# Reordering the work on each pair of tiles: the first tile's flips ahead of the small-table lookups, and the MLP moved later in the loop

A Trainium2 kernel in raw Bass, reviewed for correctness before it was run.

## The reference

~~~python
import numpy as np
import jax
import jax.numpy as jnp
def _softmax(x, axis=-1):
    return jax.nn.softmax(x, axis=axis)
def _gelu(x):
    return jax.nn.gelu(x, approximate=True)
def _silu(x):
    return jax.nn.silu(x)
def _sigmoid(x):
    return jax.nn.sigmoid(x)
def _layernorm(x, axis=-1, eps=1e-05):
    m = jnp.mean(x, axis=axis, keepdims=True)
    v = jnp.var(x, axis=axis, keepdims=True)
    return (x - m) / jnp.sqrt(v + eps)
def _scatter_add(tgt, idx, src, axis=0):
    return tgt.at[idx].add(src)
def _segment_sum(src, seg, n):
    return jax.ops.segment_sum(src, seg, n)
kernel_name = 'mk_dlrm_tower_d1_rec_r8_7f3dee'
def setup_inputs(seed: int=0):
    np.random.seed(seed)
    _w = jnp.asarray
    def _rec_inputs():
        import jax
        import jax.numpy as jnp
        _tk = jax.random.key(seed)
        ids = jnp.stack([jax.random.randint(jax.random.fold_in(_tk, 200 + f), (2048,), 0, v, jnp.int32) for f, v in enumerate([125000, 1000, 12500, 1000, 1000, 1250, 12500, 1250, 12500, 1000, 12500, 1000, 1250, 1250, 12500, 1250, 1250, 1000, 1000, 1250, 1250, 12500, 12500, 1250, 1250, 12500])], axis=1)
        tbl_0 = 0.05 * jax.random.normal(jax.random.fold_in(_tk, 500 + 0), (125000, 128), jnp.float32)
        tbl_1 = 0.05 * jax.random.normal(jax.random.fold_in(_tk, 500 + 1), (1000, 128), jnp.float32)
        tbl_2 = 0.05 * jax.random.normal(jax.random.fold_in(_tk, 500 + 2), (12500, 128), jnp.float32)
        tbl_3 = 0.05 * jax.random.normal(jax.random.fold_in(_tk, 500 + 3), (1000, 128), jnp.float32)
        tbl_4 = 0.05 * jax.random.normal(jax.random.fold_in(_tk, 500 + 4), (1000, 128), jnp.float32)
        tbl_5 = 0.05 * jax.random.normal(jax.random.fold_in(_tk, 500 + 5), (1250, 128), jnp.float32)
        tbl_6 = 0.05 * jax.random.normal(jax.random.fold_in(_tk, 500 + 6), (12500, 128), jnp.float32)
        tbl_7 = 0.05 * jax.random.normal(jax.random.fold_in(_tk, 500 + 7), (1250, 128), jnp.float32)
        tbl_8 = 0.05 * jax.random.normal(jax.random.fold_in(_tk, 500 + 8), (12500, 128), jnp.float32)
        tbl_9 = 0.05 * jax.random.normal(jax.random.fold_in(_tk, 500 + 9), (1000, 128), jnp.float32)
        tbl_10 = 0.05 * jax.random.normal(jax.random.fold_in(_tk, 500 + 10), (12500, 128), jnp.float32)
        tbl_11 = 0.05 * jax.random.normal(jax.random.fold_in(_tk, 500 + 11), (1000, 128), jnp.float32)
        tbl_12 = 0.05 * jax.random.normal(jax.random.fold_in(_tk, 500 + 12), (1250, 128), jnp.float32)
        tbl_13 = 0.05 * jax.random.normal(jax.random.fold_in(_tk, 500 + 13), (1250, 128), jnp.float32)
        tbl_14 = 0.05 * jax.random.normal(jax.random.fold_in(_tk, 500 + 14), (12500, 128), jnp.float32)
        tbl_15 = 0.05 * jax.random.normal(jax.random.fold_in(_tk, 500 + 15), (1250, 128), jnp.float32)
        tbl_16 = 0.05 * jax.random.normal(jax.random.fold_in(_tk, 500 + 16), (1250, 128), jnp.float32)
        tbl_17 = 0.05 * jax.random.normal(jax.random.fold_in(_tk, 500 + 17), (1000, 128), jnp.float32)
        tbl_18 = 0.05 * jax.random.normal(jax.random.fold_in(_tk, 500 + 18), (1000, 128), jnp.float32)
        tbl_19 = 0.05 * jax.random.normal(jax.random.fold_in(_tk, 500 + 19), (1250, 128), jnp.float32)
        tbl_20 = 0.05 * jax.random.normal(jax.random.fold_in(_tk, 500 + 20), (1250, 128), jnp.float32)
        tbl_21 = 0.05 * jax.random.normal(jax.random.fold_in(_tk, 500 + 21), (12500, 128), jnp.float32)
        tbl_22 = 0.05 * jax.random.normal(jax.random.fold_in(_tk, 500 + 22), (12500, 128), jnp.float32)
        tbl_23 = 0.05 * jax.random.normal(jax.random.fold_in(_tk, 500 + 23), (1250, 128), jnp.float32)
        tbl_24 = 0.05 * jax.random.normal(jax.random.fold_in(_tk, 500 + 24), (1250, 128), jnp.float32)
        tbl_25 = 0.05 * jax.random.normal(jax.random.fold_in(_tk, 500 + 25), (12500, 128), jnp.float32)
        _rk = jax.random.fold_in(_tk, 7)
        r_dense_features = -0.000292821 + 1.00034 * jax.random.normal(jax.random.fold_in(_rk, 101), (2048, 128), jnp.float32)
        W_top1 = 0.0405887 * jax.random.normal(jax.random.fold_in(_tk, 801), (607, 512), jnp.float32)
        W_top2 = 0.0441942 * jax.random.normal(jax.random.fold_in(_tk, 802), (512, 256), jnp.float32)
        W_top3 = 0.0625 * jax.random.normal(jax.random.fold_in(_tk, 803), (256, 1), jnp.float32)
        b_top1 = jnp.zeros((512,), jnp.float32)
        b_top2 = jnp.zeros((256,), jnp.float32)
        return (r_dense_features, ids, tbl_0, tbl_1, tbl_2, tbl_3, tbl_4, tbl_5, tbl_6, tbl_7, tbl_8, tbl_9, tbl_10, tbl_11, tbl_12, tbl_13, tbl_14, tbl_15, tbl_16, tbl_17, tbl_18, tbl_19, tbl_20, tbl_21, tbl_22, tbl_23, tbl_24, tbl_25, W_top1, b_top1, W_top2, b_top2, W_top3)
    r_dense_features, ids, tbl_0, tbl_1, tbl_2, tbl_3, tbl_4, tbl_5, tbl_6, tbl_7, tbl_8, tbl_9, tbl_10, tbl_11, tbl_12, tbl_13, tbl_14, tbl_15, tbl_16, tbl_17, tbl_18, tbl_19, tbl_20, tbl_21, tbl_22, tbl_23, tbl_24, tbl_25, W_top1, b_top1, W_top2, b_top2, W_top3 = _rec_inputs()
    def _L0_rec_setup():
        import jax, jax.numpy as jnp
        import numpy as np
        F = 26
        _TRIU_I, _TRIU_J = np.triu_indices(F + 1, k=1)
        key = jax.random.key(seed)
        k1, k2 = jax.random.split(key)
        B, D = (4096, 128)
        dense_features = jax.random.normal(k1, (B, D), dtype=jnp.float32)
        sparse_features = jax.random.normal(k2, (B, F, D), dtype=jnp.float32)
        return {'dense_features': dense_features, 'sparse_features': sparse_features}
    _L0_rec_all = _L0_rec_setup()
    _L0_rec_in = {k: v for k, v in _L0_rec_all.items() if k in ()}
    del _L0_rec_all
    return {'r_dense_features': r_dense_features, 'ids': ids, 'tbl_0': tbl_0, 'tbl_1': tbl_1, 'tbl_2': tbl_2, 'tbl_3': tbl_3, 'tbl_4': tbl_4, 'tbl_5': tbl_5, 'tbl_6': tbl_6, 'tbl_7': tbl_7, 'tbl_8': tbl_8, 'tbl_9': tbl_9, 'tbl_10': tbl_10, 'tbl_11': tbl_11, 'tbl_12': tbl_12, 'tbl_13': tbl_13, 'tbl_14': tbl_14, 'tbl_15': tbl_15, 'tbl_16': tbl_16, 'tbl_17': tbl_17, 'tbl_18': tbl_18, 'tbl_19': tbl_19, 'tbl_20': tbl_20, 'tbl_21': tbl_21, 'tbl_22': tbl_22, 'tbl_23': tbl_23, 'tbl_24': tbl_24, 'tbl_25': tbl_25, 'W_top1': W_top1, 'b_top1': b_top1, 'W_top2': W_top2, 'b_top2': b_top2, 'W_top3': W_top3}
def reference(r_dense_features, ids, tbl_0, tbl_1, tbl_2, tbl_3, tbl_4, tbl_5, tbl_6, tbl_7, tbl_8, tbl_9, tbl_10, tbl_11, tbl_12, tbl_13, tbl_14, tbl_15, tbl_16, tbl_17, tbl_18, tbl_19, tbl_20, tbl_21, tbl_22, tbl_23, tbl_24, tbl_25, W_top1, b_top1, W_top2, b_top2, W_top3):
    import jax
    import jax.numpy as jnp
    def _L0_rec_ref(dense_features, sparse_features):
        import jax, jax.numpy as jnp
        import numpy as np
        F = 26
        _TRIU_I, _TRIU_J = np.triu_indices(F + 1, k=1)
        combined = jnp.concatenate([dense_features[:, None, :], sparse_features], axis=1)
        interactions = jnp.einsum('bfd,bgd->bfg', combined, combined)
        interactions_flat = interactions[:, _TRIU_I, _TRIU_J]
        return jnp.concatenate([dense_features, interactions_flat], axis=1)
    e = jnp.stack([tbl_0[ids[:, 0]], tbl_1[ids[:, 1]], tbl_2[ids[:, 2]], tbl_3[ids[:, 3]], tbl_4[ids[:, 4]], tbl_5[ids[:, 5]], tbl_6[ids[:, 6]], tbl_7[ids[:, 7]], tbl_8[ids[:, 8]], tbl_9[ids[:, 9]], tbl_10[ids[:, 10]], tbl_11[ids[:, 11]], tbl_12[ids[:, 12]], tbl_13[ids[:, 13]], tbl_14[ids[:, 14]], tbl_15[ids[:, 15]], tbl_16[ids[:, 16]], tbl_17[ids[:, 17]], tbl_18[ids[:, 18]], tbl_19[ids[:, 19]], tbl_20[ids[:, 20]], tbl_21[ids[:, 21]], tbl_22[ids[:, 22]], tbl_23[ids[:, 23]], tbl_24[ids[:, 24]], tbl_25[ids[:, 25]]], axis=1)
    z = _L0_rec_ref(r_dense_features, e)
    z = z.reshape(z.shape[0], -1)
    h = jnp.concatenate([z, r_dense_features], axis=1)
    h = jnp.maximum(h @ W_top1 + b_top1, 0.0)
    h = jnp.maximum(h @ W_top2 + b_top2, 0.0)
    y = h @ W_top3
    return y
_drawn_inputs = setup_inputs
def setup_inputs(seed=0):
    import zlib
    import numpy as np
    out = dict(_drawn_inputs(seed))
    spreads = {'b_top1': (0.0, 0.1), 'b_top2': (0.0, 0.1)}
    factors = {}
    for name, (base, spread) in spreads.items():
        noise = np.random.default_rng([zlib.crc32(name.encode()), seed]).standard_normal(out[name].shape)
        drawn = base * np.exp(spread * noise) if base else spread * noise
        out[name] = jnp.asarray(drawn.astype(out[name].dtype))
    for name, factor in factors.items():
        out[name] = (out[name] * factor).astype(out[name].dtype)
    return out
~~~

## The kernel before

This version passed the check below.

~~~python
import concourse.bass as bass
from concourse import mybir
from contextlib import ExitStack
P = 128
TABLES = 26
F = TABLES + 1
HALF = F // 2
QUAD = 32
FEAT_PITCH = 28
GROUP = 4
LOOKED_UP = 8
GATHERED = F - LOOKED_UP
GROUPS = -(-GATHERED // GROUP)
LOOK_GROUPS = LOOKED_UP // 2
F_PER_CHUNK = 9
CHUNKS = F // F_PER_CHUNK
CHUNK = F_PER_CHUNK * HALF
G_EXT = F + HALF
BANK = 512
def pair_index(i, j):
    return i * F - i * (i + 1) // 2 + (j - i - 1)
def feature_order(table_rows):
    by_size = sorted(range(TABLES), key=lambda t: table_rows[t])
    small = sorted(by_size[:LOOKED_UP])
    return [t for t in range(TABLES) if t not in small] + small
def row_chunk(rows):
    return max(r for r in range(1, P + 1) if rows % r == 0)
def tower(nc, dense, ids, ids_in_pairs, row_numbers, tables, eye, w1_pairs, w1, b1, w2, b2, w3, out):
    fp32, fp32r, i32 = mybir.dt.float32, mybir.dt.float32r, mybir.dt.int32
    ALU = mybir.AluOpType
    ACT = mybir.ActivationFunctionType
    batch, H1, H2 = dense.shape[0], w1.shape[1], w2.shape[1]
    tiles = batch // P
    pairs = tiles // 2
    H1C, H2C = H1 // P, H2 // P
    PAIRS = F * (F - 1) // 2
    order = feature_order([t.shape[0] for t in tables])
    small = [tables[t] for t in order[GATHERED - 1:]]
    R = [row_chunk(t.shape[0]) for t in small]
    N_CHUNKS = [t.shape[0] // r for t, r in zip(small, R)]
    MAX_CHUNKS = max(N_CHUNKS)
    dense_v = dense.rearrange("(p t) d -> p t d", t=tiles)
    ids_v = ids.rearrange("(p t) f -> p t f", t=tiles)
    out_v = out.rearrange("(p t) o -> p (t o)", t=tiles)
    ctx = ExitStack()
    with ctx:
        def sb(name, shape, dt=fp32):
            return ctx.enter_context(nc.sbuf_tensor(name, shape, dt))
        def pb(name, shape):
            return ctx.enter_context(nc.psum_tensor(name, shape, fp32))
        def sem(name):
            return ctx.enter_context(nc.semaphore(name))
        idx = sb("idx", [P, 2, TABLES], i32)
        emb = sb("emb", [P, 2, GATHERED, P])
        raw = sb("raw", [P, 2, MAX_CHUNKS, P])
        hi = [sb(f"hi_{s}", [P, N_CHUNKS[s], P], fp32r) for s in range(LOOKED_UP)]
        lo = [sb(f"lo_{s}", [P, N_CHUNKS[s], P], fp32r) for s in range(LOOKED_UP)]
        row_no = sb("row_no", [P, LOOKED_UP, MAX_CHUNKS])
        id_cols = sb("id_cols", [P, LOOKED_UP, 2 * P], i32)
        marks = sb("marks", [P, 2, MAX_CHUNKS, 2 * P], fp32r)
        ident = sb("ident", [P, P])
        feats = sb("feats", [P, 2, P, FEAT_PITCH])
        dots = sb("dots", [P, G_EXT * QUAD])
        pair_dots = sb("pair_dots", [P, 2, F, HALF])
        xT = sb("xT", [P, CHUNKS + 1, 2, P])
        w1p_sb = sb("w1p_sb", [CHUNK, CHUNKS, H1])
        w1a_sb = sb("w1a_sb", [P, H1])
        w1b_sb = sb("w1b_sb", [P, H1])
        w1d_sb = sb("w1d_sb", [P, H1])
        w2_sb = sb("w2_sb", [P, H1C, H2])
        w3_sb = sb("w3_sb", [P, H2C])
        b1_sb = sb("b1_sb", [P, H1C])
        b2_sb = sb("b2_sb", [P, H2C])
        h1T = sb("h1T", [P, H1C, 2 * P])
        h2T = sb("h2T", [P, H2C, 2 * P])
        y_sb = sb("y_sb", [P, tiles])
        flip_ps = pb("flip_ps", [P, 2, GROUP, P])
        gram_ps = pb("gram_ps", [P, QUAD, QUAD])
        pairs_ps = pb("pairs_ps", [P, CHUNKS + 1, P])
        mlp_ps = pb("mlp_ps", [P, 2, BANK])
        s_ident = sem("ident_loaded")
        s_weights = sem("weights_loaded")
        s_raw = [sem(f"raw_table_loaded_{v}") for v in range(2)]
        s_rows = sem("row_numbers_loaded")
        s_cols = sem("id_columns_loaded")
        s_hi = sem("tables_hi")
        s_lo = sem("tables_lo")
        s_marked = sem("tables_marked")
        s_looked = sem("tables_looked_up")
        s_idx = [sem(f"idx_loaded_{u}") for u in range(2)]
        s_emb = [[sem(f"emb_{u}_{k}") for k in range(GROUPS)] for u in range(2)]
        s_dense = [sem(f"dense_loaded_{u}") for u in range(2)]
        s_free = sem("load_slots_free")
        s_open = sem("gather_slots_open")
        s_zeroed = sem("psum_zeroed")
        s_flip = sem("groups_flipped")
        s_kept = [sem("even_groups_kept"), sem("odd_groups_kept")]
        s_gram = sem("tiles_grammed")
        s_blocks = sem("dots_transposed")
        s_unroll = sem("tiles_unrolled")
        s_pairs = sem("tiles_paired")
        s_xT = sem("tiles_in_xT")
        s_w1d = sem("w1_dense_summed")
        s_mm = sem("mlp_products")
        s_act = sem("mlp_activations")
        s_out = sem("out_stored")
        block = ctx.enter_context(nc.Block())
        PER_PAIR = LOOK_GROUPS + 2 * GROUPS
        assert PER_PAIR % 2 == 0
        LOOK, TILE = 0, [LOOK_GROUPS, LOOK_GROUPS + GROUPS]
        def kept_before(i, m, bank):
            return PER_PAIR // 2 * i + (m + 1 - bank) // 2
        def features_in(k):
            return range(GROUP * k, min(GROUP * (k + 1), GATHERED))
        def tables_in(k):
            return [f for f in features_in(k) if f]
        STEPS = H1C + H2C + 1
        def once_then_loop(engine, body):
            body(0, True)
            with engine.Fori(1, pairs) as i:
                body(i, False)
        @block.sync
        def _(sp):
            def load_idx(i, u):
                sp.dma_start(idx[:, u:u + 1, :], ids_v[:, bass.ds(2 * i + u, 1), :]).then_inc(s_idx[u], 16)
            def load_dense(i, u):
                sp.dma_start(emb[:, u, 0:1, :], dense_v[:, bass.ds(2 * i + u, 1), :]).then_inc(s_dense[u], 16)
            def load_columns(i):
                sp.dma_start(id_cols[:, :, :], ids_in_pairs[bass.ds(i, 1), :, :].broadcast_to(
                    [P, LOOKED_UP, 2 * P])).then_inc(s_cols, 16)
            load_idx(0, 0)
            load_idx(0, 1)
            load_columns(0)
            sp.dma_start(row_no[:, :, :], row_numbers).then_inc(s_rows, 16)
            sp.dma_start(ident[:, :], eye).then_inc(s_ident, 16)
            load_dense(0, 0)
            load_dense(0, 1)
            for s in range(LOOKED_UP):
                if s >= 2:
                    sp.wait_ge(s_lo, s - 1)
                sp.dma_start(raw[0:R[s], s % 2, 0:N_CHUNKS[s], :],
                             small[s].rearrange("(p c) d -> p c d", c=N_CHUNKS[s])).then_inc(s_raw[s % 2], 16)
            sp.dma_start(w1p_sb[:, :, :], w1_pairs).then_inc(s_weights, 16)
            sp.dma_start(w1a_sb[:, :], w1[0:P, :]).then_inc(s_weights, 16)
            sp.dma_start(w1b_sb[:, :], w1[P + PAIRS:2 * P + PAIRS, :]).then_inc(s_weights, 16)
            sp.dma_start(w2_sb[:, :, :], w2.rearrange("(c p) n -> p c n", p=P)).then_inc(s_weights, 16)
            sp.dma_start(w3_sb[:, :], w3).then_inc(s_weights, 16)
            sp.dma_start(b1_sb[:, :], b1).then_inc(s_weights, 16)
            sp.dma_start(b2_sb[:, :], b2).then_inc(s_weights, 16)
            with sp.Fori(1, pairs) as i:
                sp.wait_ge(s_marked, LOOKED_UP * i)
                sp.sem_inc(s_free, 1)
                load_columns(i)
                for u in range(2):
                    sp.wait_ge(s_flip, GROUPS * (2 * (i - 1) + u + 1))
                    sp.sem_inc(s_free, 1)
                    load_idx(i, u)
                    sp.wait_ge(s_pairs, 2 * i + u - 1)
                    sp.sem_inc(s_free, 1)
                    load_dense(i, u)
            sp.wait_ge(s_act, 1 + STEPS * pairs)
            sp.dma_start(out_v, y_sb[:, :]).then_inc(s_out, 16)
            sp.wait_ge(s_out, 16)
        @block.gpsimd
        def _(pool):
            def body(i, first):
                for u in range(2):
                    pool.wait_ge(s_idx[u], 16 * i + 16)
                    if not first:
                        pool.wait_ge(s_flip, GROUPS * (2 * (i - 1) + u + 1))
                    pool.sem_inc(s_open, 1)
                    for k in range(GROUPS):
                        for f in tables_in(k):
                            nc.gpsimd.indirect_dma_start(
                                emb[:, u, f, :], None, tables[order[f - 1]][:, :],
                                bass.IndirectOffsetOnAxis(ap=idx[:, u, order[f - 1]:order[f - 1] + 1], axis=0),
                            ).then_inc(s_emb[u][k], 16)
            once_then_loop(pool, body)
        @block.tensor
        def _(pe):
            def flip(i, u, first):
                for k in range(GROUPS):
                    m = TILE[u] + k
                    bank = m % 2
                    pe.wait_ge(s_emb[u][k], 16 * len(tables_in(k)) * (i + 1))
                    pe.wait_ge(s_kept[bank], kept_before(i, m, bank))
                    if k == 0:
                        pe.wait_ge(s_dense[u], 16 * (i + 1))
                    for f in features_in(k):
                        last = nc.tensor.transpose(flip_ps[:, bank, f % GROUP, :], emb[:, u, f, :], ident[:, :])
                    last.then_inc(s_flip, 1)
            def look_up(i, first):
                for s in range(LOOKED_UP):
                    m = LOOK + s // 2
                    if s % 2 == 0 and not (first and m < 2):
                        pe.wait_ge(s_kept[m % 2], kept_before(i, m, m % 2))
                    if first:
                        pe.wait_ge(s_lo, s + 1)
                    pe.wait_ge(s_marked, LOOKED_UP * i + s + 1)
                    n = 2 * N_CHUNKS[s]
                    for c in range(n):
                        part = (hi, lo)[c % 2][s]
                        last = nc.tensor.matmul(
                            flip_ps[:, m % 2, 2 * (s % 2):2 * (s % 2) + 2, :], part[0:R[s], c // 2, :],
                            marks[0:R[s], s % 2, c // 2, :], start=(c == 0), stop=(c == n - 1))
                    last.then_inc(s_looked, 1)
            def gram(i, u, first):
                for bank in range(2):
                    pe.wait_ge(s_kept[bank], kept_before(i, TILE[u] + GROUPS, bank))
                if not first or u:
                    pe.wait_ge(s_blocks, 2 * (2 * i + u))
                for n in range(QUAD):
                    for j in range(P // QUAD):
                        row = feats[:, u, QUAD * j + n, 0:F]
                        last = nc.tensor.matmul(gram_ps[QUAD * j:QUAD * j + F, n, 0:F], row, row,
                                                start=True, stop=True)
                last.then_inc(s_gram, 1)
            def pair_rows(i, u, first):
                pe.wait_ge(s_unroll, 2 * i + u + 1)
                if not first:
                    pe.wait_ge(s_xT, 2 * i + u)
                rows = pair_dots[:, u, :, :].rearrange("p f k -> p (f k)")
                for c in range(CHUNKS):
                    nc.tensor.transpose(pairs_ps[0:CHUNK, c, :], rows[:, CHUNK * c:CHUNK * (c + 1)], ident[:, :])
                nc.tensor.transpose(pairs_ps[:, CHUNKS, :], emb[:, u, 0, :], ident[:, :]).then_inc(s_pairs, 1)
            def mlp(i):
                pe.wait_ge(s_xT, 2 * i + 2)
                for q in range(H1C + H2C):
                    bank = mlp_ps[:, q % 2, 0:2 * P]
                    if q != 1:
                        pe.wait_ge(s_act, 1 + STEPS * i + max(q - 1, 0))
                    if q < H1C:
                        for c in range(CHUNKS):
                            nc.tensor.matmul(bank, w1p_sb[:, c, q * P:(q + 1) * P], xT[0:CHUNK, c, :, :],
                                             start=(c == 0), stop=False)
                        last = nc.tensor.matmul(bank, w1d_sb[:, q * P:(q + 1) * P], xT[:, CHUNKS, :, :],
                                                start=False, stop=True)
                    else:
                        if q == H1C:
                            pe.wait_ge(s_act, 1 + STEPS * i + H1C)
                        for c in range(H1C):
                            last = nc.tensor.matmul(bank, w2_sb[:, c, (q - H1C) * P:(q - H1C + 1) * P],
                                                    h1T[:, c, :], start=(c == 0), stop=(c == H1C - 1))
                    last.then_inc(s_mm, 1)
                pe.wait_ge(s_act, 1 + STEPS * i + H1C + H2C)
                for u in range(2):
                    for c in range(H2C):
                        last = nc.tensor.matmul(mlp_ps[:, 0, u:u + 1], h2T[:, c, u * P:(u + 1) * P],
                                                w3_sb[:, c:c + 1], start=(c == 0), stop=(c == H2C - 1))
                last.then_inc(s_mm, 1)
            pe.wait_ge(s_ident, 16)
            pe.wait_ge(s_zeroed, 1)
            look_up(0, True)
            flip(0, 0, True)
            gram(0, 0, True)
            flip(0, 1, True)
            pair_rows(0, 0, True)
            gram(0, 1, True)
            pe.wait_ge(s_weights, 16 * 7)
            pe.wait_ge(s_w1d, 1)
            with pe.Fori(1, pairs) as i:
                look_up(i, False)
                flip(i, 0, False)
                pair_rows(i - 1, 1, False)
                mlp(i - 1)
                gram(i, 0, False)
                flip(i, 1, False)
                pair_rows(i, 0, False)
                gram(i, 1, False)
            pair_rows(pairs - 1, 1, False)
            mlp(pairs - 1)
        def keep(engine, copy, i, u, bank):
            for k in range(GROUPS):
                m = TILE[u] + k
                if m % 2 == bank:
                    n = len(features_in(k))
                    engine.wait_ge(s_flip, GROUPS * (2 * i + u) + k + 1)
                    copy(feats[:, u, :, GROUP * k:GROUP * k + n],
                         flip_ps[:, bank, 0:n, :].rearrange("d f p -> d p f")).then_inc(s_kept[bank], 1)
        def keep_looked(engine, copy, i, k):
            m = LOOK + k
            f = GATHERED + 2 * k
            engine.wait_ge(s_looked, LOOKED_UP * i + 2 * k + 2)
            copy(feats[:, :, :, f:f + 2].rearrange("d u p f -> d f u p"),
                 flip_ps[:, m % 2, :, :].rearrange("d (f u) p -> d f u p", u=2)).then_inc(s_kept[m % 2], 1)
        @block.vector
        def _(dve):
            def unroll(i, u):
                dve.wait_ge(s_gram, 2 * i + u + 1)
                for g0, n in ((0, F), (F, HALF)):
                    nc.vector.transpose(
                        dots[:, g0 * QUAD:(g0 + n) * QUAD].rearrange("p (g f) -> p g f", f=QUAD),
                        gram_ps[:, :, 0:n].rearrange("p n g -> p g n")).then_inc(s_blocks, 1)
                dve.wait_ge(s_blocks, 2 * (2 * i + u + 1))
                src = bass.AP(tensor=dots, offset=QUAD, ap=[[G_EXT * QUAD, P], [QUAD + 1, F], [QUAD, HALF]])
                nc.vector.tensor_copy(pair_dots[:, u, :, :], src).then_inc(s_unroll, 1)
            def mark(i, s, first):
                if not (first and s < 2):
                    dve.wait_ge(s_looked, LOOKED_UP * i + s - 1)
                for c in range(N_CHUNKS[s]):
                    last = nc.vector.tensor_scalar(marks[0:R[s], s % 2, c, :], id_cols[0:R[s], s, :],
                                                   row_no[0:R[s], s, c:c + 1], None, ALU.is_equal)
                last.then_inc(s_marked, 1)
            def mark_two(i, first):
                dve.wait_ge(s_cols, 16 * i + 16)
                for s in range(2):
                    mark(i, s, first)
            def body(i, last):
                for s in range(2, LOOKED_UP):
                    mark(i, s, False)
                    if s % 4 == 3:
                        keep_looked(dve, nc.vector.tensor_copy, i, s // 2 - 1)
                for u in range(2):
                    keep(dve, nc.vector.tensor_copy, i, u, 0)
                    if u == 1 and not last:
                        mark_two(i + 1, False)
                    unroll(i, u)
            nc.vector.memset(gram_ps[:, :, :], 0.0)
            nc.vector.memset(pairs_ps[:, :, :], 0.0).then_inc(s_zeroed, 1)
            dve.wait_ge(s_rows, 16)
            mark_two(0, True)
            for s in range(LOOKED_UP):
                dve.wait_ge(s_hi, s + 1)
                nc.vector.tensor_tensor(lo[s][0:R[s], :, :], raw[0:R[s], s % 2, 0:N_CHUNKS[s], :],
                                        hi[s][0:R[s], :, :].bitcast(fp32), ALU.subtract).then_inc(s_lo, 1)
            dve.wait_ge(s_weights, 16 * 7)
            nc.vector.tensor_tensor(w1d_sb[:, :], w1a_sb[:, :], w1b_sb[:, :], ALU.add).then_inc(s_w1d, 1)
            with dve.Fori(0, pairs - 1) as i:
                body(i, False)
            body(pairs - 1, True)
        @block.scalar
        def _(act):
            def keep_pairs(i, u):
                act.wait_ge(s_pairs, 2 * i + u + 1)
                nc.scalar.copy(xT[:, :, u, :], pairs_ps[:, :, :]).then_inc(s_xT, 1)
            def mlp(i):
                for q in range(H1C + H2C):
                    act.wait_ge(s_mm, STEPS * i + q + 1)
                    h, b, c = (h1T, b1_sb, q) if q < H1C else (h2T, b2_sb, q - H1C)
                    nc.scalar.activation(h[:, c, :], mlp_ps[:, q % 2, 0:2 * P], ACT.Relu,
                                         bias=b[:, c:c + 1]).then_inc(s_act, 1)
                act.wait_ge(s_mm, STEPS * (i + 1))
                nc.scalar.copy(y_sb[:, bass.ds(2 * i, 2)], mlp_ps[:, 0, 0:2]).then_inc(s_act, 1)
            def keep_odd_looked(i):
                for k in range(1, LOOK_GROUPS, 2):
                    keep_looked(act, nc.scalar.copy, i, k)
            act.sem_inc(s_act, 1)
            for s in range(LOOKED_UP):
                act.wait_ge(s_raw[s % 2], 16 * (s // 2 + 1))
                nc.scalar.copy(hi[s][0:R[s], :, :], raw[0:R[s], s % 2, 0:N_CHUNKS[s], :]).then_inc(s_hi, 1)
            keep_odd_looked(0)
            keep(act, nc.scalar.copy, 0, 0, 1)
            keep(act, nc.scalar.copy, 0, 1, 1)
            keep_pairs(0, 0)
            act.wait_ge(s_weights, 16 * 7)
            with act.Fori(1, pairs) as i:
                keep_odd_looked(i)
                keep(act, nc.scalar.copy, i, 0, 1)
                keep_pairs(i - 1, 1)
                mlp(i - 1)
                keep(act, nc.scalar.copy, i, 1, 1)
                keep_pairs(i, 0)
            keep_pairs(pairs - 1, 1)
            mlp(pairs - 1)
def kernel(**inputs):
    import numpy as np
    import concourse.bacc as bacc
    from concourse.bass_utils import run_bass_kernel_spmd
    nc = bacc.Bacc("TRN2", target_bir_lowering=False, num_devices=1)
    arrays = {}
    def dram(name, a):
        a = np.ascontiguousarray(a)
        arrays[name] = a
        return nc.dram_tensor(name, a.shape, mybir.dt.from_np(a.dtype), kind="ExternalInput").ap()
    dense = dram("dense", inputs["r_dense_features"])
    ids_a = np.asarray(inputs["ids"])
    ids = dram("ids", ids_a)
    tables = [dram(f"tbl_{f}", inputs[f"tbl_{f}"]) for f in range(TABLES)]
    order = feature_order([t.shape[0] for t in tables])
    small = order[GATHERED - 1:]
    pairs = dense.shape[0] // (2 * P)
    ids_in_pairs = ids_a[:, small].reshape(P, pairs, 2, LOOKED_UP).transpose(1, 3, 2, 0).reshape(
        pairs, LOOKED_UP, 2 * P)
    n_chunks = np.array([tables[t].shape[0] // row_chunk(tables[t].shape[0]) for t in small])
    chunk = np.arange(n_chunks.max())
    row_numbers = (np.arange(P)[:, None, None] * n_chunks[:, None] + chunk).astype(np.float32)
    w1 = np.asarray(inputs["W_top1"])
    place = [0] + [t + 1 for t in order]
    rows = np.empty((F_PER_CHUNK, HALF, CHUNKS), np.int64)
    for f in range(F):
        for k in range(1, HALF + 1):
            i, j = sorted((place[f], place[(f + k) % F]))
            rows[f % F_PER_CHUNK, k - 1, f // F_PER_CHUNK] = P + pair_index(i, j)
    w1_pairs = w1[rows.reshape(CHUNK, CHUNKS)]
    def columns(a):
        return np.asarray(a).reshape(-1, P).T
    out = nc.dram_tensor("out_y", (dense.shape[0], 1), mybir.dt.float32, kind="ExternalOutput").ap()
    tower(nc, dense, ids, dram("ids_in_pairs", ids_in_pairs), dram("row_numbers", row_numbers), tables,
          dram("eye", np.eye(P, dtype=np.float32)), dram("w1_pairs", w1_pairs),
          dram("w1", w1), dram("b1", columns(inputs["b_top1"])), dram("w2", inputs["W_top2"]),
          dram("b2", columns(inputs["b_top2"])), dram("w3", columns(inputs["W_top3"])), out)
    r = run_bass_kernel_spmd(nc, [arrays], core_ids=[0])
    return r.results[0]["out_y"]
~~~

## The change

The kernel flips gathered features through two PSUM banks, looks up the eight small tables by one-hot matmuls, then forms Gram matrices and runs the MLP. The change numbers the bank groups of a pair so that tile 0's five flip groups come first, the four lookup groups next and tile 1's five flip groups last. DVE one-hot marking and TensorE lookups then follow the first flips, and the previous pair's MLP moves behind the second tile's flips. The VectorE and ScalarE evacuations are reordered to match, with even groups on VectorE and odd groups on ScalarE.

~~~diff
--- before.py
+++ after.py
@@ -106,9 +106,9 @@
         s_out = sem("out_stored")
         block = ctx.enter_context(nc.Block())
         PER_PAIR = LOOK_GROUPS + 2 * GROUPS
         assert PER_PAIR % 2 == 0
-        LOOK, TILE = 0, [LOOK_GROUPS, LOOK_GROUPS + GROUPS]
+        TILE, LOOK = [0, GROUPS + LOOK_GROUPS], GROUPS
         def kept_before(i, m, bank):
             return PER_PAIR // 2 * i + (m + 1 - bank) // 2
         def features_in(k):
             return range(GROUP * k, min(GROUP * (k + 1), GATHERED))
@@ -182,18 +182,19 @@
                 for k in range(GROUPS):
                     m = TILE[u] + k
                     bank = m % 2
                     pe.wait_ge(s_emb[u][k], 16 * len(tables_in(k)) * (i + 1))
-                    pe.wait_ge(s_kept[bank], kept_before(i, m, bank))
+                    if not first or m >= 2:
+                        pe.wait_ge(s_kept[bank], kept_before(i, m, bank))
                     if k == 0:
                         pe.wait_ge(s_dense[u], 16 * (i + 1))
                     for f in features_in(k):
                         last = nc.tensor.transpose(flip_ps[:, bank, f % GROUP, :], emb[:, u, f, :], ident[:, :])
                     last.then_inc(s_flip, 1)
             def look_up(i, first):
                 for s in range(LOOKED_UP):
                     m = LOOK + s // 2
-                    if s % 2 == 0 and not (first and m < 2):
+                    if s % 2 == 0:
                         pe.wait_ge(s_kept[m % 2], kept_before(i, m, m % 2))
                     if first:
                         pe.wait_ge(s_lo, s + 1)
                     pe.wait_ge(s_marked, LOOKED_UP * i + s + 1)
@@ -249,23 +250,23 @@
                                                 w3_sb[:, c:c + 1], start=(c == 0), stop=(c == H2C - 1))
                 last.then_inc(s_mm, 1)
             pe.wait_ge(s_ident, 16)
             pe.wait_ge(s_zeroed, 1)
+            flip(0, 0, True)
             look_up(0, True)
-            flip(0, 0, True)
             gram(0, 0, True)
             flip(0, 1, True)
             pair_rows(0, 0, True)
             gram(0, 1, True)
             pe.wait_ge(s_weights, 16 * 7)
             pe.wait_ge(s_w1d, 1)
             with pe.Fori(1, pairs) as i:
-                look_up(i, False)
                 flip(i, 0, False)
                 pair_rows(i - 1, 1, False)
-                mlp(i - 1)
+                look_up(i, False)
                 gram(i, 0, False)
                 flip(i, 1, False)
+                mlp(i - 1)
                 pair_rows(i, 0, False)
                 gram(i, 1, False)
             pair_rows(pairs - 1, 1, False)
             mlp(pairs - 1)
@@ -305,17 +306,20 @@
                 dve.wait_ge(s_cols, 16 * i + 16)
                 for s in range(2):
                     mark(i, s, first)
             def body(i, last):
+                keep(dve, nc.vector.tensor_copy, i, 0, 0)
                 for s in range(2, LOOKED_UP):
                     mark(i, s, False)
-                    if s % 4 == 3:
+                    if s % 2 and (LOOK + s // 2 - 1) % 2 == 0:
                         keep_looked(dve, nc.vector.tensor_copy, i, s // 2 - 1)
-                for u in range(2):
-                    keep(dve, nc.vector.tensor_copy, i, u, 0)
-                    if u == 1 and not last:
-                        mark_two(i + 1, False)
-                    unroll(i, u)
+                if (LOOK + LOOK_GROUPS - 1) % 2 == 0:
+                    keep_looked(dve, nc.vector.tensor_copy, i, LOOK_GROUPS - 1)
+                unroll(i, 0)
+                keep(dve, nc.vector.tensor_copy, i, 1, 0)
+                if not last:
+                    mark_two(i + 1, False)
+                unroll(i, 1)
             nc.vector.memset(gram_ps[:, :, :], 0.0)
             nc.vector.memset(pairs_ps[:, :, :], 0.0).then_inc(s_zeroed, 1)
             dve.wait_ge(s_rows, 16)
             mark_two(0, True)
@@ -341,25 +345,26 @@
                                          bias=b[:, c:c + 1]).then_inc(s_act, 1)
                 act.wait_ge(s_mm, STEPS * (i + 1))
                 nc.scalar.copy(y_sb[:, bass.ds(2 * i, 2)], mlp_ps[:, 0, 0:2]).then_inc(s_act, 1)
             def keep_odd_looked(i):
-                for k in range(1, LOOK_GROUPS, 2):
-                    keep_looked(act, nc.scalar.copy, i, k)
+                for k in range(LOOK_GROUPS):
+                    if (LOOK + k) % 2:
+                        keep_looked(act, nc.scalar.copy, i, k)
             act.sem_inc(s_act, 1)
             for s in range(LOOKED_UP):
                 act.wait_ge(s_raw[s % 2], 16 * (s // 2 + 1))
                 nc.scalar.copy(hi[s][0:R[s], :, :], raw[0:R[s], s % 2, 0:N_CHUNKS[s], :]).then_inc(s_hi, 1)
+            keep(act, nc.scalar.copy, 0, 0, 1)
             keep_odd_looked(0)
-            keep(act, nc.scalar.copy, 0, 0, 1)
             keep(act, nc.scalar.copy, 0, 1, 1)
             keep_pairs(0, 0)
             act.wait_ge(s_weights, 16 * 7)
             with act.Fori(1, pairs) as i:
-                keep_odd_looked(i)
                 keep(act, nc.scalar.copy, i, 0, 1)
                 keep_pairs(i - 1, 1)
+                keep_odd_looked(i)
+                keep(act, nc.scalar.copy, i, 1, 1)
                 mlp(i - 1)
-                keep(act, nc.scalar.copy, i, 1, 1)
                 keep_pairs(i, 0)
             keep_pairs(pairs - 1, 1)
             mlp(pairs - 1)
 def kernel(**inputs):
~~~

## The check

The check is the build for the chip, then a run in the instruction-level simulator with its race detector on. The run must end, and the outputs must be finite and agree with the reference within bounds. The ways it can end:

A. it passes
B. a data race: two accesses to the same memory (SBUF, PSUM or DRAM) that nothing orders, a PSUM bank conflict among them
C. a semaphore race: a wait that different increments can meet, or an increment or clear that is not ordered with a wait and can change what the wait sees
D. deadlock or hang: instructions wait on each other for ever, whether the build finds the cycle, the simulator stops, or the run times out
E. NaN or inf turns up in an output or on the way
F. wrong values: finite, but they differ from the reference by more than the check allows
G. a read of memory that was never written or still holds another tile's data, or an access out of bounds
H. the build refuses the kernel: no space, an operand or instruction that the hardware rules do not allow, or a check of the builder such as low-precision accumulation
I. the chip stops the program with an error

## The review, before the run

Numbers used: `pairs` = 8, `GROUPS` = 5, `LOOK_GROUPS` = 4, `PER_PAIR` = 14. Before, lookup was m = 0..3, tile 0 was 4..8 and tile 1 was 9..13. After, tile 0 is m = 0..4, lookup is 5..8 and tile 1 is 9..13.

**feats, read by `gram` (least trusted).** `gram` is not in the diff. It still waits `kept_before(i, TILE[u] + GROUPS, bank)` and then reads `feats[:, u, QUAD * j + n, 0:F]`, all 27 features.
- For u = 1 the bound is 9 + 5 = 14, which covers every group of the pair.
- For u = 0 the bound used to be 4 + 5 = 9, covering lookup and tile 0. It is now 0 + 5 = 5, which covers only tile 0's flips: `s_kept[0]` ≥ 7i+3 and `s_kept[1]` ≥ 7i+2.
- Features 19..26 come from `keep_looked`, m = 5..8. Full cover would need 7i+5 and 7i+4.

Other orderings could close the gap, so each was followed.
- In `look_up`, s = 4 (m = 7) waits `s_kept[1]` ≥ 7i+3, which proves m = 5.
- In `look_up`, s = 6 (m = 8) waits `s_kept[0]` ≥ 7i+4, which proves m = 6.
- Nothing on TensorE proves m = 7 (ScalarE, features 23 and 24) or m = 8 (VectorE, features 25 and 26) before `gram(i, 0)`.
- The `s_blocks` wait is skipped at (0, 0). Later it counts only the previous tile's `unroll`.
- The `s_marked` waits do not help: `mark(i, 7)` precedes `keep_looked(..., 3)` on VectorE, and VectorE does not wait for ScalarE's m = 7.

The m = 8 case is certain in time as well. VectorE starts that copy only at `s_looked` ≥ 8i+8, and TensorE goes straight from that last lookup into `gram`. In pair 0 the read would be of bytes that were never written. In later pairs it would see the previous pair's rows. ScalarE's m = 7 copy probably finishes in time during mark 7, but the read is still unordered against that write.

**flip_ps.** The guards are right. m = 0 and 1 of pair 0 need no wait; every later group waits on the preceding group of its bank. `flip(i, 1)` at m = 9 and 10 waits for m = 7 and 8, but that comes after `gram(i, 0)`.

**s_kept counts.** VectorE keeps 0, 2, 4, 6, 8, 10, 12. ScalarE keeps 1, 3, 5, 7, 9, 11, 13. That is seven each per pair, in rising order on one engine, so the counts are sound.

**marks, id_cols.** `mark` waits `8i + s - 1`, so slot s%2 is free. `load_columns(i)` waits `s_marked` ≥ 8i. Safe.

**xT, pairs_ps, mlp_ps.** `keep_pairs(i-1, 1)` follows ScalarE's `mlp(i-2)`, and `keep_pairs(i, 0)` follows `mlp(i-1)`. `pair_rows` waits `s_xT`. Safe.

**feats reuse across pairs.** Writes for pair i follow flips or lookups that TensorE issues after pair i−1's Grams. Safe.

**Deadlock.** TensorE runs flip 0, pair_rows, look_up, gram 0, flip 1, mlp, pair_rows, gram 1. ScalarE runs keep 0, keep_pairs, odd lookups, keep 1, mlp, keep_pairs. VectorE runs keep 0, marks with even lookups, unroll 0, keep 1, mark_two, unroll 1. Each wait names an earlier event in these orders, and `load_dense(i, 1)` needs only `pair_rows(i-1, 1)`. No cycle.

**Build, shapes, PSUM.** Tiles, shapes and operand forms are unchanged, and PSUM use stays at seven banks. No numerics changed.

The remaining doubt is which report comes first: the unordered access on `feats`, or the unwritten read in pair 0. ScalarE's already issued but unordered write of features 23 and 24 favours the race detector at the first Gram matmul.

A 0.02, B 0.86, C 0.01, D 0.01, E 0.04, F 0.02, G 0.03, H 0.01, I 0.00

Forecast: B

## The result

The version failed with a data race.

~~~text
RaceCondition: Single-core race (core 0)
READ(feats) without proper synchronization with prior op WRITE(feats) which is Activation instruction #12, but this READ is only synchronized with Activation instructions through #11.
Prior Instruction I-1815 : ACT TensorCopy wait:S[tables_looked_up]>=6 out=[dt.float32@feats_set+23:[[7168, 128], [1, 2], [28, 256]]] in=[dt.float32@flip_ps_set+512:[[1024, 128], [1, 512]]]  update:S[odd_groups_kept]++1
Current Instruction I-582 :  PE Matmult wait:S[odd_groups_kept]>=2 out=[dt.float32@gram_ps_set:[[1024, 27], [1, 27]]] in=[dt.float32@feats_set:[[7168, 128], [1, 27]], dt.float32@feats_set:[[7168, 128], [1, 27]]] start_tensor_calc=True stop_tensor_calc=True tile_size=(128, 32) tile_position=(0, 0) 
~~~

## The repair

A later version passed the same check. Against the failing version:

~~~diff
--- before.py
+++ after.py
@@ -207,7 +207,7 @@
                     last.then_inc(s_looked, 1)
             def gram(i, u, first):
                 for bank in range(2):
-                    pe.wait_ge(s_kept[bank], kept_before(i, TILE[u] + GROUPS, bank))
+                    pe.wait_ge(s_kept[bank], kept_before(i, (TILE[1], PER_PAIR)[u], bank))
                 if not first or u:
                     pe.wait_ge(s_blocks, 2 * (2 * i + u))
                 for n in range(QUAD):
~~~

## Why

`gram` uses one expression, `kept_before(i, TILE[u] + GROUPS, bank)`, to say that every feature copy it needs has been made. It counts all bank groups numbered below `TILE[u] + GROUPS`. In the passing version the lookup groups were m = 0..3 and tile 0's flips were m = 4..8. For u = 0 the bound was therefore 4 + 5 = 9, and it included the lookups.

The change sets `TILE, LOOK = [0, GROUPS + LOOK_GROUPS], GROUPS`. Tile 0 becomes m = 0..4, the lookups m = 5..8, tile 1 m = 9..13. `gram` was left alone, so its bound for u = 0 became 0 + 5 = 5.

In pair 0 that gives these waits:
- bank 0: (5 + 1) // 2 = 3, covering m = 0, 2, 4;
- bank 1: 5 // 2 = 2, covering m = 1, 3.

`gram` still reads `feats[:, u, QUAD * j + n, 0:F]`, all 27 features. Features 19 to 26 are written by `keep_looked` at m = 5..8.

The message can be counted out. The ACT write goes to `feats_set+23`, and 23 = 19 + 2·2, so k = 2 and m = 7. Its wait `S[tables_looked_up]>=6` is 8·0 + 2·2 + 2, which places it in pair 0. Counting ScalarE's copies, eight `hi` copies, m = 1, m = 3 and m = 5 make eleven, so m = 7 is #12.

The reader's wait is `S[odd_groups_kept]>=2`. TensorE is nevertheless synchronized through #11. For m = 7, `look_up` at s = 4 had already waited for `s_kept[1]` ≥ 7 // 2 = 3, which proves m = 5. No TensorE wait before `gram(0, 0)` proves m = 7.

By the code, bank 0 has the same gap. `look_up` at s = 6 proves m = 6, but nothing proves VectorE's m = 8 copy of features 25 and 26. That copy waits for the last lookup, and TensorE goes straight from that lookup into `gram`. The run stopped with a report that names only the ScalarE write, so the tool never named this one. The same shortfall exists in later trips, with waits of 7i + 3 and 7i + 2; they were not reached.

The repair replaces the bound with `(TILE[1], PER_PAIR)[u]`.
- For u = 0 it is 9: bank 0 waits for 7i + 5 (m = 0, 2, 4, 6, 8) and bank 1 for 7i + 4 (m = 1, 3, 5, 7). That is every writer of `feats[:, 0]` in the pair.
- For u = 1 it is 14, the same as 9 + 5, so that arm changes nothing.

This is a cure. The semaphores are incremented by the copies themselves, and TensorE now waits for the last of them. The numbers for u = 0 are those of the version before the change.

The rest of the change has no part in the fault: the moved `mlp`, the altered guards in `flip` and `look_up`, and the parity tests in `body` and `keep_odd_looked`. All of it stays in the version that passed.

The evidence does not settle what values the unordered reads would have produced. A repair raising only bank 1's wait was not run; by the arithmetic it would leave m = 8 open.

## On a chip

Yes, by the code: VectorE's m = 8 copy starts only when the last lookup has completed, while TensorE proceeds at once to matmuls that read features 25 and 26, so early rows would be expected to be stale (the previous pair's features, or leftover SBUF contents in pair 0) and the result silently wrong. The Trainium skill, in "Trainium Architecture — The Big Picture", says that engines run independently and that unsynchronized concurrent access to the same memory is a real hazard. No chip run is shown.

## The review in hindsight

The review named the fault and its letter. The deciding step was to evaluate a line outside the diff with the new numbering: "It is now 0 + 5 = 5, which covers only tile 0's flips". It then asked whether any other wait closed the gap and found that, of the four lookup copies, those in `look_up` prove only m = 5 and m = 6. That matches the tool's "only synchronized with Activation instructions through #11".

It also chose correctly between a race and an unwritten read. It held that VectorE's m = 8 copy would be late in time, but that ScalarE's already issued write of features 23 and 24 favoured the race detector. The report names that write. Its remark that the m = 7 copy "probably finishes in time" remains an estimate that no output settles. It has no bearing on the ordering: the read is unordered either way.

## What to carry to other kernels

When groups that share a counting semaphore are renumbered or reordered, recompute every wait derived from the numbering, including those in functions the change does not touch. A bound such as "start of this tile plus its length" covers other producers only while they are numbered before it. For each reader, list all writers of the slice it reads and check that the wait, in real numbers, reaches the last one on each engine. A wait that happens to prove some of those writers, as in `look_up` here, does not prove the rest.
